# A change to a kernel

A Trainium2 kernel in raw Bass. Each change is traced through the code before it is run; then its result is given, and at the end why.

## The inputs

From the reference program:

~~~python
kernel_name = 'mk_hybrid_d1_jaxref_r8_6d8276'
~~~

The reference program's inputs, by name, type and shape:

~~~text
L0_attn_a_x: float32 [4, 1024, 256]
L0_attn_a_W_rvk: float32 [768, 256]
L0_attn_a_W_out: float32 [256, 256]
L0_attn_a_time_decay: float32 [256]
L0_attn_a_time_first: float32 [256]
L0_attn_b_wq: float32 [256, 256]
L0_attn_b_bq: float32 [256]
L0_attn_b_wk: float32 [256, 256]
L0_attn_b_bk: float32 [256]
L0_attn_b_wv: float32 [256, 256]
L0_attn_b_bv: float32 [256]
L0_attn_b_wg: float32 [256, 256]
L0_attn_b_bg: float32 [256]
L0_attn_b_wo: float32 [256, 256]
L0_attn_b_bo: float32 [256]
L0_attn_b_gn_w: float32 [256]
L0_attn_b_gn_b: float32 [256]
L0_attn_b_gamma: float32 [16]
L0_ffn_router_w: float32 [256, 64]
L0_ffn_router_bias: float32 [64]
L0_ffn_wg: float32 [64, 256, 64]
L0_ffn_wu: float32 [64, 256, 64]
L0_ffn_wd: float32 [64, 64, 256]
L0_ffn_swg: float32 [2, 256, 256]
L0_ffn_swu: float32 [2, 256, 256]
L0_ffn_swd: float32 [2, 256, 256]
~~~

## The kernel

This version passes the check below. Parts that the changes do not touch are left out, as marked.

~~~python
from contextlib import ExitStack
import concourse.bass as bass
from concourse import mybir
P = 128
F32 = mybir.dt.float32
BF16 = mybir.dt.bfloat16
I32 = mybir.dt.int32
U32 = mybir.dt.uint32
ALU = mybir.AluOpType
ACT = mybir.ActivationFunctionType
AX_X = mybir.AxisListType.X
EPS = 1e-5
class Arena:
    def __init__(self, tensor, floats):
        self.tensor, self.floats, self.at = tensor, floats, 0
# ... lines 16 to 32 left out
    def __init__(self, nc, ctx, phase):
        self.nc, self.phase, self.known = nc, phase, {}
        ctx.callback(self.release)
# ... lines 36 to 42 left out
class Chain:
    def __init__(self, engine, sem, per_turn=0, turn=0, before=0):
        self.engine, self.sem, self.n = engine, sem, 0
        self.base = per_turn * turn + before
    def step(self, instruction):
        self.n += 1
        instruction.then_inc(self.sem, 1)
    def settled(self):
        self.engine.wait_ge(self.sem, self.base + self.n)
    def link(self, instruction):
        self.step(instruction)
        self.settled()
# ... lines 55 to 58 left out
def time_mix(nc, k, x, w_rvk, w_out, time_decay, time_first):
    B, T, C = x.shape
    TB = T // P
    CH = C // P
    N = 512
    BLK = N // P
    HALVES = B * T // N
    UNITS = HALVES * CH
    RING = 4
    R_MIN = 36.0
    assert T == 2 * N and CH == 2 and BLK == 4 and 2 * C == N
    arena = k.arena
    arena.at = 0
# ... lines 72 to 75 left out
    first = arena.take(CH)
# ... lines 77 to 79 left out
    stats = arena.take(HALVES, BLK, 6)
    moments = arena.take(HALVES, BLK, 2)
    rstd = arena.take(HALVES, BLK)
    offset = arena.take(HALVES, BLK)
    xn = arena.take(2, BLK, C)
    xnt = arena.take(2, CH, N)
# ... lines 86 to 103 left out
        sem = Sems(nc, ctx, "mix")
        rkv = [[ctx.enter_context(nc.psum_tensor(f"mix_{g}{c}", [P, N], F32)) for g in "kvr"] for c in range(2)]
        banks = [ctx.enter_context(nc.psum_tensor(f"mix_{g}", [P, N], F32)) for g in ("tp", "op")]
# ... lines 107 to 140 left out
                    act.wait_ge(sem("tp_full"), CH * g + c + 1)
# ... lines 142 to 172 left out
            def normalise(g):
                act.wait_ge(sem("rstd_ready"), g + 1)
                if g >= 2:
                    act.wait_ge(sem("tp_full"), CH * (g - 1))
                for j in range(BLK):
                    act.activation(xn[:, g % 2, j, :], k.res[:, BLK * g + j, :], ACT.Identity,
                                   bias=offset[:, g, j:j + 1], scale=rstd[:, g, j:j + 1]).then_inc(sem("xn_ready"), 1)
# ... lines 180 to 207 left out
                    last.then_inc(sem("tp_full"), 1)
# ... lines 209 to 249 left out
            def power(g):
                pool.wait_ge(sem("var_ready"), g + 1)
                steps.link(pool.tensor_tensor(rstd[:, g], rstd[:, g], k.minus_half[:, 0:BLK], ALU.pow))
                pool.tensor_tensor(offset[:, g], offset[:, g], rstd[:, g], ALU.mult).then_inc(sem("rstd_ready"), 1)
# ... lines 254 to 269 left out
            steps = Chain(dve, sem("steps"))
# ... lines 271 to 288 left out
                dve.sem_inc(sem("var_ready"), 1)
# ... lines 290 to 306 left out
                dve.wait_ge(sem("steps"), steps.n - 1)
# ... lines 308 to 340 left out
class Slots:
    TAIL = 8
    NOWHERE = 32768
    def __init__(self, nc, tokens, width, experts, choices):
        self.tiles = tokens * choices // P + experts
        self.pairs = tokens * choices
        assert self.pairs <= self.NOWHERE
        self.x = nc.dram_tensor("slots_x", (self.tiles * P, width + self.TAIL), F32, kind="Internal").ap()
        self.y = nc.dram_tensor("slots_y", (self.tiles * P, width), F32, kind="Internal").ap()
        self.y_of = nc.dram_tensor("pairs_y", (self.pairs, width), F32, kind="Internal").ap()
        self.expert = nc.dram_tensor("slots_expert", (self.tiles,), I32, kind="Internal").ap()
class Choices:
    def __init__(self, k, sem, ring, transfers, first=0):
        self.k, self.sem, self.ring, self.transfers, self.first = k, sem, ring, transfers, first
        self.G, self.K = ring.shape[1], ring.shape[2]
    def free(self, engine, t):
        if t - self.first >= self.G:
            engine.wait_ge(self.sem("added"), 2 * self.K * ((t - self.first - self.G) // 2 + 1))
    def gather(self, pool, t, apart=False):
# ... lines 360 to 369 left out
    def load(self, sp, t):
        self.free(sp, t)
        rows = self.k.slots.y_of.rearrange("(t p i) d -> t p i d", p=P, i=self.K)
        sp.dma_start(self.ring[:, t % self.G], rows[t]).then_inc(self.sem(f"in{t % self.G}_0"), 16)
# ... lines 374 to 376 left out
    def add_part(self, dve, pair, turn, place, i):
        k = self.k
        for j in range(2):
# ... lines 380 to 383 left out
            else:
                dve.wait_ge(self.sem("added"), 2 * self.K * (pair - self.first // 2) + 2 * i + j - 1)
            tile = one_tile(k.res, 2 * pair + j)
            weight = k.gate[:, bass.ds(2 * pair + j, 1), i:i + 1].rearrange("p o i -> p (o i)")
            dve.scalar_tensor_tensor(tile, self.ring[:, place + j, i, :], weight, tile, ALU.mult, ALU.add)\
# ... lines 389 to 395 stand in the diff
    K = 4
    KH = D // P
    BLK = 4
    N = BLK * P
    NB = NT // BLK
    SH = sw_d.shape[0] // P
    NX = k.slots.tiles
    slots = k.slots
# ... lines 404 to 406 left out
    W = x_slots.shape[1]
    arena = k.arena
    arena.at = 0
    TRING, LRING, HRING = 4, 3, SH + 2
    xn = arena.take(NT, W)
# ... lines 412 to 414 left out
    chosen = arena.take(BLK * E // 2).bitcast(BF16)
    biased = arena.take(BLK, E)
    place = arena.take(BLK, E)
    newer = arena.take(BLK, E)
    picked = arena.take(BLK * K, E)
    ends = arena.take(NB, E)
    hot = [arena.take(BLK * K * E // 2).bitcast(BF16).rearrange("p (t e) -> p t e", e=E) for _ in range(LRING)]
    logit = [arena.take(BLK, E) for _ in range(LRING)]
    xnt = [arena.take(KH, N)]
    assert arena.at <= E * D
    wd = arena.take(E, D, at=0)
    arena.at = E * D
    wgu = arena.take(KH, E, 2 * F)
    slot, gate = k.slot, k.gate
    expert_row = arena.take(NX).bitcast(I32)
    at_experts = arena.at
    rstd = arena.take(NB, BLK)
    offset = arena.take(NB, BLK)
    if FFN_LATER:
        at_experts = arena.at
    count = arena.take(2, E)
    over = arena.take(E).bitcast(I32)
    rows = arena.take(2, E).bitcast(I32)
    fresh = arena.take(E)
    since = arena.take(E)
    shift = arena.take(E)
    place_of = arena.take(E)
    rows_of = arena.take(E)
    moved = arena.take(E)
    slot_f = arena.take(BLK * K)
    row = arena.take(BLK * K).bitcast(I32)
    within = arena.take(BLK * K).bitcast(I32)
    odd = arena.take(BLK * K).bitcast(I32)
# ... lines 448 to 453 left out
    rw = arena.take(KH, E)
    bias = arena.take(E)
    stats = arena.take(BLK, 6)
    moments = arena.take(NB, BLK, 2)
    best = arena.take(BLK, 8)
    which = arena.take(BLK, 8).bitcast(U32)
    choices_of = arena.take(BLK, K)
# ... lines 461 to 467 stand in the diff
    xin = arena.take(XRING, 2, W)
    xt = arena.take(XTRING, 2 * KH * P)
# ... lines 470 to 481 left out
    G = 8
    if sum_tiles:
        arena.at = 0
        chosen_y = arena.take(G, K, D)
# ... lines 486 to 488 left out
        late_xnt = arena.take(2, KH * N).rearrange("p r (h n) -> p r h n", n=N)
        GRING, LATE_HRING = 3, 2 * SH
# ... lines 491 to 496 stand in the diff
    assert 1 <= FB < NB - AHEAD + 2
    with ExitStack() as ctx:
        sem = Sems(nc, ctx, phase)
        wide = [ctx.enter_context(nc.psum_tensor(f"{phase}_wide{i}", [P, 2, N], F32)) for i in range(2)]
        narrow = [ctx.enter_context(nc.psum_tensor(f"{phase}_narrow{i}", [P, N], F32)) for i in range(4)]
        tp = narrow[0][:, :]
        down_ps = narrow[1][:, :].rearrange("p (j d) -> p j d", d=D)
        lg = narrow[2][:, 0:BLK * E].rearrange("p (j e) -> p j e", e=E)
        ranks = narrow[3][:, :].rearrange("p (j e) -> p j e", e=E)
# ... lines 506 to 509 left out
        handed = {"slots": sem("slots_handed"), "y": sem("y_handed")}
# ... lines 511 to 515 left out
        def route_sync(sp):
            sp.dma_start(rw, router_w.rearrange("(h p) n -> p h n", p=P)).then_inc(sem("rw"), 16)
            sp.dma_start(bias, router_bias.rearrange("(o e) -> o e", o=1).to_broadcast([P, E])).then_inc(sem("bias"), 16)
# ... lines 519 to 524 left out
            for n in range(NB):
                if n == NB - 2:
# ... lines 527 to 530 left out
                    sp.dma_start(expert_row[0:1], slots.expert.rearrange("(o n) -> o n", o=1)).then_inc(sem("expert_in"), 16)
                if n == NB - 1:
                    sp.wait_ge(sem("gu_full"), SH * FB)
                    load_down(XN_END // D, SGU_END // D)
                    sp.wait_ge(sem("picks_done"), NB)
                    load_down(SGU_END // D, E)
                if n < NB - 1:
                    sp.wait_ge(sem(f"landed{n}"), LANDED)
                    load_down(BLK * n * W // D, BLK * (n + 1) * W // D)
            sp.wait_ge(sem("expert_in"), 16)
            sp.wait_ge(sem("wgu"), 16)
            hand_over(sp, "slots")
        def route_tensor(pe):
            def transposes(n, h):
                pe.wait_ge(sem("xn_done"), BLK * (n + 1))
# ... lines 546 to 550 left out
                last.then_inc(sem("tp_full"), 1)
            def logits(n):
                pe.wait_ge(sem("tp_read"), KH * (n + 1))
                if n:
                    pe.wait_ge(sem("lg_copied"), n)
# ... lines 556 to 559 left out
                last.then_inc(sem("lg_full"), 1)
            def rank(n):
                pe.wait_ge(sem("chosen_ready"), n + 1)
                if n:
                    pe.wait_ge(sem("ranks_read"), n)
# ... lines 565 to 571 left out
                last.then_inc(sem("ranked"), 1)
# ... lines 573 to 592 left out
            pe.wait_ge(k.const_ready, k.CONSTS)
# ... lines 594 to 603 stand in the diff
            pe.wait_ge(sem("shared_w"), 32)
# ... lines 605 to 627 left out
            pe.wait_ge(sem("tp_full"), KH * NB)
            pe.wait_ge(sem("lg_full"), NB)
            pe.wait_ge(sem("ranked"), NB)
            pe.wait_ge(sem("gu_full"), SH * FB)
            pe.wait_ge(sem("down_full"), 2 * FB)
            hand_over(pe, "slots")
        def route_scalar(act):
# ... lines 635 to 643 stand in the diff
                    if n - TRING < FB:
                        act.wait_ge(sem("gu_full"), SH * (n - TRING + 1))
                    act.wait_ge(sem("lg_full"), n - TRING + 1)
                act.activation(xnt[n % TRING][:, h, :], tp_of(n, h)[:, :], ACT.Copy).then_inc(sem("tp_read"), 1)
            def keep_logits(n):
                act.wait_ge(sem("lg_biased"), n + 1)
                if n >= LRING:
                    act.wait_ge(sem("picks_done"), n - LRING + 1)
                act.activation(logit[n % LRING], lg[:, :, :], ACT.Copy).then_inc(sem("lg_copied"), 1)
            def silu(n, j):
                q = SH * n + j
                act.wait_ge(sem("gu_full"), q + 1)
# ... lines 656 to 666 stand in the diff
            keep_transposes(2, 0)
            keep_transposes(2, 1)
# ... lines 669 to 692 left out
            act.wait_ge(sem("xn_done"), BLK * NB)
            act.wait_ge(sem("tp_read"), KH * NB)
            act.wait_ge(sem("lg_copied"), NB)
# ... lines 696 to 698 left out
        def route_gpsimd(pool):
            pool.iota(tile_no[0:NX // 2], [[P, 2]], base=0, channel_multiplier=2 * P,
                      allow_small_or_imprecise_dtypes=True).then_inc(sem("tables"), 1)
            powers = Chain(pool, sem("power_steps"))
            def power(first, end):
                pool.wait_ge(sem("var_ready"), end)
                powers.link(pool.tensor_tensor(rstd[:, first:end], rstd[:, first:end],
                                               k.minus_half[:, 0:BLK * (end - first)].rearrange("p (n j) -> p n j", j=BLK),
                                               ALU.pow))
                pool.tensor_tensor(offset[:, first:end], offset[:, first:end], rstd[:, first:end], ALU.mult)\
                    .then_inc(sem("moments_ready"), end - first)
            if scatters:
                pool.iota(xn[:, :, D + K:D + 2 * K], [[K * P, NT], [1, K]], base=-slots.NOWHERE, channel_multiplier=K,
# ... lines 712 to 720 stand in the diff
                pool.wait_ge(sem("xn_done"), BLK * (n + 1))
                pool.wait_ge(sem("slots_ready"), n + 2 if n else 1)
                for j in range(BLK):
                    if n == 0 and j == BLK // 2:
                        pool.wait_ge(sem("slots_ready"), 2)
                    t = BLK * n + j
                    for i in range(K):
# ... lines 728 to 735 stand in the diff
            steps = Chain(dve, sem("steps"))
            def statistics(n):
# ... lines 738 to 745 left out
                dve.sem_inc(sem("var_ready"), 1)
            def normalise_first(first):
                dve.wait_ge(sem("moments_ready"), 1)
                for j in range(first, BLK):
                    dve.tensor_scalar(xn[:, j, 0:D], k.res[:, j, :], rstd[:, 0, j:j + 1], offset[:, 0, j:j + 1],
                                      ALU.mult, ALU.add).then_inc(sem("xn_done"), 1)
            def choose(n):
                hots = hot[n % LRING]
# ... lines 754 to 760 stand in the diff
                for j in range(BLK):
                    steps.step(dve.max(best[:, j, :], biased[:, j, :]))
# ... lines 763 to 766 left out
                choice = xn[:, BLK * n:BLK * (n + 1), D:D + K] if scatters else choices_of
# ... lines 768 to 774 left out
                dve.sem_inc(sem("chosen_ready"), 1)
            def slots_of(n):
                now, old = n % 2, (n + 1) % 2
                dve.wait_ge(sem("ranked"), n + 1)
# ... lines 779 to 786 left out
                dve.sem_inc(sem("ranks_read"), 1)
# ... lines 788 to 817 left out
                    dve.sem_inc(sem("slots_ready"), 1)
# ... lines 819 to 825 left out
                dve.wait_ge(sem("lg_copied"), n + 1)
# ... lines 827 to 830 left out
                dve.sem_inc(sem("picks_done"), 1)
            def multiply(n, j):
                q = SH * n + j
                dve.wait_ge(sem("sg_ready"), q + 1)
                if q >= HRING:
                    dve.wait_ge(sem("down_full"), 2 * ((q - HRING) // SH + 1))
                dve.tensor_tensor(sht[:, q % HRING, :], sg[:, q % 2, :], up_ps[q % 2][:, :], ALU.mult)\
                    .then_inc(sem("sht_ready"), 1)
# ... lines 839 to 842 left out
            def name_pages():
# ... lines 844 to 847 left out
                for j in range(2):
                    steps.link(dve.tensor_scalar(passed, every_end[0:HALF], tile_no[0:HALF, j:j + 1], None, ALU.is_le))
                    steps.link(dve.tensor_reduce(tile_expert[0:HALF, j:j + 1], passed, AX_X, ALU.add))
# ... lines 851 to 874 stand in the diff
                    add_down(n - 1, 1)
                multiply(n, 2)
# ... lines 877 to 922 left out
            def load(n):
                if n >= XRING:
                    sp.wait_ge(exp_sem("xt_full"), n - XRING + 1)
                    if scatters:
                        sp.wait_ge(exp_sem("targets"), (n - XRING) // 2 + 1)
                sp.dma_start(xin[:, n % XRING], x_v[n]).then_inc(exp_sem(f"x_in{n % XRING}"), 16)
# ... lines 929 to 1132 left out
        choices = Choices(k, sum_sem, chosen_y, 1) if sum_tiles else None
# ... lines 1134 to 1147 left out
                sp.wait_ge(sum_sem("added"), 2 * K * PAIRS * (n + 1))
# ... lines 1149 to 1151 left out
            def transposes(m, h):
                pe.wait_ge(sum_sem("xn_done"), m + 1)
                if m or h:
                    pe.wait_ge(sum_sem("tp_read"), KH * m + h)
                for j in range(BLK):
                    last = pe.transpose(tp[:, j * P:(j + 1) * P], late_xn[:, m, j, h * P:(h + 1) * P], k.ident[:, :])
                last.then_inc(sum_sem("tp_full"), 1)
# ... lines 1159 to 1201 left out
            def normalise(m):
                n = FB + m
                for j in range(BLK):
                    last = act.activation(late_xn[:, m, j, :], k.res[:, BLK * n + j, :], ACT.Identity,
                                          bias=offset[:, n, j:j + 1], scale=rstd[:, n, j:j + 1])
                last.then_inc(sum_sem("xn_done"), 1)
            def keep_transposes(m, h):
                act.wait_ge(sum_sem("tp_full"), KH * m + h + 1)
                if m >= 2:
                    act.wait_ge(sum_sem("gu_full"), SH * (m - 1))
                act.activation(late_xnt[:, m % 2, h, :], tp[:, :], ACT.Copy).then_inc(sum_sem("tp_read"), 1)
# ... lines 1213 to 1240 left out
            def multiply(q):
                dve.wait_ge(sum_sem("sg_ready"), q + 1)
                if q >= LATE_HRING:
                    dve.wait_ge(sum_sem("down_full"), 2 * ((q - LATE_HRING) // SH + 1))
                dve.tensor_tensor(late_sht[:, q % LATE_HRING, :], late_sg[:, q % GRING, :], late_up_ps[q % GRING][:, :], ALU.mult)\
                    .then_inc(sum_sem("sht_ready"), 1)
# ... lines 1247 to 1288 left out
        def _(dve):
            route_vector(dve)
# ... lines 1291 to 1297 stand in the diff
    HEADS = gamma.shape[0]
    DH = D // HEADS
    CH = D // P
    HC = HEADS // CH
    GR = 4
    BLK = 4
    N = BLK * P
    T = TB * P
    H = TB // BLK
    COUNT = float(T * DH)
# ... lines 1308 to 1313 stand in the diff
    bias_t = arena.take(3, CH)
# ... lines 1315 to 1323 left out
    stats = arena.take(BLK, 6)
    moments = arena.take(BLK, 2)
    rstd = arena.take(BLK)
    offset = arena.take(BLK)
    xn = arena.take(TB, D)
    xnt = arena.take(H, CH, N)
# ... lines 1330 to 1333 left out
    qm = arena.take(CH, 2, T)
# ... lines 1335 to 1340 stand in the diff
    masked = arena.take(2, GR, 4 * P)
    turned = arena.take(GR, CH, 2, P, at=masked_at)
    reverse = arena.take(P, at=masked_at + GR * 4 * P)
# ... lines 1344 to 1351 stand in the diff
    sums = arena.take(2, CH)
    row_parts = arena.take(CH, TB)
# ... lines 1354 to 1362 stand in the diff
    LQ = SH * LATE
    assert LATE == 2 and 2 * SH * P == T
# ... lines 1365 to 1371 left out
    assert len(late_sht) == LQ
# ... lines 1373 to 1378 stand in the diff
        tp, rt = bank("tp"), bank("rt")
        pj = [bank(f"pj{i}") for i in range(2)]
        sc = [bank(f"sc{g}") for g in range(GR)]
# ... lines 1382 to 1406 left out
        def _(sp):
# ... lines 1408 to 1413 left out
                         allow_slow_non_contiguous=True).then_inc(sem("gamma"), 16)
            sp.dma_start(late_sd, sw_d.rearrange("(j p) n -> p j n", p=P)).then_inc(sem("late_d_w"), 16)
            for h in range(CH):
                sp.dma_start(wqk[:, h], w_qk[h * P:(h + 1) * P]).then_inc(sem("w_qk"), 16)
            column(bias_t[:, 0], b_q, sem("w_qk"))
            column(bias_t[:, 1], b_k, sem("w_qk"))
            for h in range(CH):
                sp.dma_start(wvg[:, h], w_vg[h * P:(h + 1) * P]).then_inc(sem("w_vg"), 16)
            column(bias_t[:, 2], b_vg[D:2 * D], sem("w_vg"))
            rows(bias_v, b_vg[0:D], D, sem("w_vg"))
            sp.wait_ge(sem("powers"), 1)
# ... lines 1425 to 1435 left out
            sp.dma_start(wo, w_o.rearrange("(h p) n -> p h n", p=P)).then_inc(sem("w_o"), 16)
# ... lines 1437 to 1442 stand in the diff
                pe.wait_ge(sem("late_xn"), m + 1)
# ... lines 1444 to 1476 left out
                    last.then_inc(sem("tp_full") if c == 0 else sem("tx_full"), 1)
# ... lines 1478 to 1524 left out
                    last.then_inc(sem("tp_full"), 1)
# ... lines 1526 to 1528 left out
                                pe.wait_ge(sem("sc_read"), GR * (TB * b + j) + g + 1)
# ... lines 1530 to 1575 left out
            pe.wait_ge(sem("w_qk"), 16 * LOADS)
# ... lines 1577 to 1579 left out
            pe.wait_ge(sem("w_vg"), 16 * LOADS)
# ... lines 1581 to 1586 left out
            pe.wait_ge(sem("reverse"), 2)
            pe.wait_ge(sem("w_o"), 16 * LOADS)
# ... lines 1589 to 1607 stand in the diff
            output(B - 1, last_one=True)
        @block.scalar
        def _(act):
            act.preload_act_table(ACT.Silu)
            def late_normalise(m):
                n = first_late + m
                for j in range(BLK):
                    last = act.activation(late_xn[:, m, j, :], k.res[:, BLK * n + j, :], ACT.Identity,
                                          bias=late_offset[:, n, j:j + 1], scale=late_rstd[:, n, j:j + 1])
# ... lines 1617 to 1635 left out
                act.wait_ge(sem("tp_full"), tp_project(b, h, first) + 1)
# ... lines 1637 to 1658 left out
                act.wait_ge(sem("tp_full"), tp_chunks(b) + j + 1)
# ... lines 1660 to 1666 left out
            def chunks(b):
                for j in range(TB):
                    keep_keys(b, j)
                    if j:
# ... lines 1671 to 1676 stand in the diff
            def squares(b):
                act.wait_ge(sem("mean_ready"), b + 1)
                for c in range(CH):
                    act.activation(square[:, c, :], ret[:, c, :], ACT.Square, bias=minus_mean[:, c:c + 1],
                                   accum_out=sums[:, 1, c:c + 1]).then_inc(sem("squared"), 1)
# ... lines 1682 to 1691 left out
            act.wait_ge(sem("w_qk"), 16 * LOADS)
            add_bias(0, 0, range(2 * CH))
            normalise(0, 1)
            act.wait_ge(sem("w_vg"), 16 * LOADS)
# ... lines 1696 to 1698 left out
            for g in range(GR):
                act.wait_ge(sem("decay_turned"), g + 1)
                act.activation(decay[:, g].rearrange("p c q n -> p (c q n)"), sc[g][:, :], ACT.Copy)\
                    .then_inc(sem("decay_ready"), 1)
# ... lines 1703 to 1708 stand in the diff
                add_bias(b + 1, 1, range(3))
# ... lines 1710 to 1720 left out
        def _(pool):
            powers_made = Chain(pool, sem("power_steps"))
            def layernorm_power(n):
                pool.wait_ge(sem("var_ready"), n + 1)
# ... lines 1725 to 1763 left out
            def gather(b, tiles):
                for t in tiles:
                    choices.gather(pool, TB * b + t, apart=b > 0)
# ... lines 1767 to 1782 left out
            pool.wait_ge(sem("w_o"), 16 * LOADS)
            add_output_bias(0)
            gather(1, [4, 5])
            for b in range(B - 1):
# ... lines 1787 to 1796 stand in the diff
                    decay_k(b + 1, h)
                    decay_q(b + 1, h)
# ... lines 1799 to 1804 stand in the diff
            dve.sem_inc(sem("tp_read"), 1)
            dve.sem_inc(sem("rt_read"), 1)
            dve.sem_inc(sem("up_read"), 1)
            dve.sem_inc(sem("pjv_read"), 2)
            def statistics(b, h):
# ... lines 1810 to 1823 left out
                dve.sem_inc(sem("var_ready"), 1)
# ... lines 1825 to 1852 left out
                                      ALU.mult).then_inc(sem("sc_read"), 1)
                dve.wait_ge(sem("sc_read"), GR + GR * (TB * b + j + 1))
# ... lines 1855 to 1871 left out
            def mean(b):
                dve.wait_ge(sem("rt_full"), RT_TURN * b + TB + 1)
                dve.tensor_scalar(minus_mean, rt[:, 0:CH], -1.0 / COUNT, None, ALU.mult).then_inc(sem("rt_read"), 1)
                dve.wait_ge(sem("rt_read"), 1 + RT_TURN * b + TB + 1)
                dve.sem_inc(sem("mean_ready"), 1)
            def variance(b):
                dve.wait_ge(sem("rt_full"), RT_TURN * b + TB + 2)
                dve.tensor_scalar(group_scale, rt[:, 0:CH], 1.0 / COUNT, EPS, ALU.mult, ALU.add)\
                    .then_inc(sem("rt_read"), 1)
                dve.wait_ge(sem("rt_read"), 1 + RT_TURN * b + TB + 2)
                dve.sem_inc(sem("group_var"), 1)
# ... lines 1883 to 1906 left out
            def output(b):
                dve.wait_ge(sem("bias_added"), b + 1)
                for i in range(TB // 2):
                    dve.wait_ge(sem("rt_full"), RT_TURN * b + TB + 2 + i + 1)
                    tiles = k.res[:, bass.ds(TB * b + 2 * i, 2), :]
                    dve.tensor_tensor(tiles, tiles, outs[i % 2][:, :].rearrange("p (j d) -> p j d", d=D), ALU.add)\
                        .then_inc(sem("rt_read"), 1)
            c = Chain(dve, sem("setup"))
            dve.wait_ge(sem("gamma"), 16)
# ... lines 1916 to 1959 left out
            dve.sem_inc(sem("sc_read"), GR)
            dve.wait_ge(sem("decay"), 16 * 4 * CH)
            dve.wait_ge(sem("blocks"), 3)
            def chunks(b):
# ... lines 1964 to 1986 stand in the diff
            variance(B - 1)
# ... lines 1988 to 1993 stand in the diff
        def sb(name, shape, dt):
            return ctx.enter_context(nc.sbuf_tensor(name, shape, dt))
# ... lines 1996 to 2021 left out
    def make_constants(self, pool):
# ... lines 2023 to 2037 left out
        pool.sem_inc(self.const_ready, self.CONSTS - 2)
def program(nc, x, w_rvk, w_out, time_decay, time_first, w_qk, w_vg, w_o, b_q, b_k, b_vg, b_o, gn_w, gn_b, gamma,
            router_w, router_bias, w_gu, w_d, sw_gu, sw_d, out):
    with ExitStack() as ctx:
# ... lines 2042 to 2049 stand in the diff
    from concourse.bass_utils import run_bass_kernel_spmd
    a, b, f = "L0_attn_a_", "L0_attn_b_", "L0_ffn_"
    g = {n: np.asarray(v) for n, v in inputs.items()}
    D = g[a + "x"].shape[-1]
# ... lines 2054 to 2085 left out
~~~

## The check

Each version is built for the chip and then run in the instruction-level simulator with its race detector on. The run must end, and the outputs must be finite and agree with the reference within bounds. A version can fail by a data race, a semaphore race, a deadlock, NaN or inf, wrong values, a read of memory that it has not written, or a refusal by the build. The simulator fills memory that was never written with NaN and refuses most reads of bytes that still belong to an earlier tile.

## Change 1, to the kernel above

~~~diff
--- before.py
+++ after.py
@@ -389,7 +389,7 @@
                 .then_inc(self.sem("added"), 1)
     def settled(self, dve, pairs):
         dve.wait_ge(self.sem("added"), 2 * self.K * (pairs - self.first // 2))
-def experts(nc, k, phase, turn, scatters, early, sum_tiles, router_w, router_bias, w_gu, w_d, sw_gu, sw_d, out=None):
+def experts(nc, k, phase, turn, scatters, early, sum_tiles, router_w, router_bias, w_gu, w_d, sw_gu, sw_d, out=None, first=None):
     NT, D = k.res.shape[1], k.res.shape[2]
     E = router_w.shape[1]
     F = w_d.shape[1]
@@ -461,7 +461,7 @@
     xnt += [arena.take(KH, N) for _ in range(TRING - 1)]
     sg = arena.take(2, N)
     sht = arena.take(HRING, N)
-    assert arena.at <= k.ZERO_AT
+    assert arena.at <= (first.TOP if first else k.ZERO_AT)
     arena.at = at_experts
     XRING, XTRING, YRING, RING = (8, 2, 4, 8) if scatters else (5, 3, 4, 8)
     HTRING = 3 if scatters else 4
@@ -491,6 +491,11 @@
         late_sg = arena.take(GRING, N)
         late_sht = arena.take(LATE_HRING, N)
         assert arena.at <= E * D + 2 * KH * E * F
+    if first:
+        ends, count, rows = first.ends, first.count, first.rows
+        place_of, rows_of, shift = first.place_of, first.rows_of, first.shift
+    SEEN = first.BLOCKS if first else 0
+    DONE = 1 if first else 0
     AHEAD = 3
     LANDED = 16 * BLK * K
     WD_LOADS = NB + 2
@@ -594,10 +599,16 @@
             transposes(0, 0)
             transposes(0, 1)
             pe.wait_ge(sem("rw"), 16)
-            logits(0)
-            transposes(1, 0)
-            transposes(1, 1)
-            rank(0)
+            if first:
+                pe.sem_inc(sem("lg_full"), 1)
+                pe.sem_inc(sem("ranked"), 1)
+                transposes(1, 0)
+                transposes(1, 1)
+            else:
+                logits(0)
+                transposes(1, 0)
+                transposes(1, 1)
+                rank(0)
             logits(1)
             transposes(2, 0)
             transposes(2, 1)
@@ -635,9 +646,10 @@
             act.preload_act_table(ACT.Silu)
             def normalise(n, tiles=BLK):
                 act.wait_ge(sem("moments_ready"), n + 1)
+                shifts, scales = (first.offset, first.rstd) if n < SEEN else (offset, rstd)
                 for j in range(tiles):
                     act.activation(xn[:, BLK * n + j, 0:D], k.res[:, BLK * n + j, :], ACT.Identity,
-                                   bias=offset[:, n, j:j + 1], scale=rstd[:, n, j:j + 1]).then_inc(sem("xn_done"), 1)
+                                   bias=shifts[:, n, j:j + 1], scale=scales[:, n, j:j + 1]).then_inc(sem("xn_done"), 1)
             def keep_transposes(n, h):
                 act.wait_ge(sem("tp_full"), KH * n + h + 1)
                 if n >= TRING:
@@ -656,11 +668,17 @@
                 if q >= 2:
                     act.wait_ge(sem("sht_ready"), q - 1)
                 act.activation(sg[:, q % 2, :], gate_ps[q % 2][:, :], ACT.Silu).then_inc(sem("sg_ready"), 1)
-            normalise(0, 2)
-            keep_transposes(0, 0)
-            keep_transposes(0, 1)
-            normalise(1)
-            keep_logits(0)
+            if first:
+                act.sem_inc(sem("xn_done"), BLK * first.ROWS)
+                act.sem_inc(sem("lg_copied"), 1)
+                keep_transposes(0, 0)
+                keep_transposes(0, 1)
+            else:
+                normalise(0, 2)
+                keep_transposes(0, 0)
+                keep_transposes(0, 1)
+                normalise(1)
+                keep_logits(0)
             keep_transposes(1, 0)
             keep_transposes(1, 1)
             normalise(2)
@@ -712,9 +730,12 @@
                           allow_small_or_imprecise_dtypes=True).then_inc(sem("tables"), 1)
             else:
                 pool.memset(xn[:, :, D:W], 0.0).then_inc(sem("tables"), 1)
-            power(0, 1)
-            power(1, 2)
-            power(2, 5)
+            if first:
+                pool.sem_inc(sem("moments_ready"), SEEN)
+            else:
+                power(0, 1)
+                power(1, 2)
+                power(2, 5)
             pool.wait_ge(k.slots_zeroed, 16 * k.ZEROINGS)
             pool.wait_ge(sem("tables"), 2)
             for n in range(NB):
@@ -728,8 +749,10 @@
                         pool.indirect_dma_start(out=x_slots, in_=xn[:, t, :], in_offset=None,
                                                 out_offset=bass.IndirectOffsetOnAxis(ap=slot[:, t, i:i + 1], axis=0))\
                             .then_inc(sem(f"landed{n}"), 16)
-                if n == 1:
-                    power(5, 8)
+                if n == 0 and first:
+                    power(SEEN, NB)
+                if n == 1 and not first:
+                    power(5, NB)
             pool.wait_ge(sem("moments_ready"), NB)
             hand_over(pool, "slots")
         def route_vector(dve):
@@ -754,7 +777,7 @@
                 by_choice = hots.rearrange("p (t i) e -> p t i e", i=K)
                 sums = chosen.rearrange("p (t e) -> p t e", e=E)
                 dve.wait_ge(sem("lg_full"), n + 1)
-                if n == 0:
+                if n == DONE:
                     dve.wait_ge(sem("bias"), 16)
                 steps.link(dve.tensor_tensor(biased, lg[:, :, :], bias.unsqueeze(1).to_broadcast([P, BLK, E]), ALU.add))
                 dve.sem_inc(sem("lg_biased"), 1)
@@ -851,24 +874,41 @@
                 steps.link(dve.tensor_copy(tile_expert_i[0:HALF], tile_expert[0:HALF]))
                 steps.link(dve.tensor_scalar(tile_expert_i[0:HALF], tile_expert_i[0:HALF], E - 1, None, ALU.bitwise_and))
                 dve.sem_inc(sem("tile_expert"), 1)
-            statistics(0)
-            statistics(1)
-            normalise_first(2)
-            for n in range(2, 5):
-                statistics(n)
-            choose(0)
-            slots_of(0)
-            statistics(5)
-            choose(1)
-            slots_of(1)
-            multiply(0, 0)
-            choose(2)
-            pick_gates(0)
-            multiply(0, 1)
-            slots_of(2)
-            pick_gates(1)
-            statistics(6)
-            statistics(7)
+            if first:
+                dve.sem_inc(sem("var_ready"), SEEN)
+                dve.sem_inc(sem("lg_biased"), 1)
+                dve.sem_inc(sem("ranks_read"), 1)
+                dve.sem_inc(sem("chosen_ready"), 1)
+                dve.sem_inc(sem("picks_done"), 1)
+                dve.sem_inc(sem("slots_ready"), 2)
+                for n in range(SEEN, NB):
+                    statistics(n)
+                choose(1)
+                slots_of(1)
+                multiply(0, 0)
+                choose(2)
+                multiply(0, 1)
+                slots_of(2)
+                pick_gates(1)
+            else:
+                statistics(0)
+                statistics(1)
+                normalise_first(2)
+                for n in range(2, 5):
+                    statistics(n)
+                choose(0)
+                slots_of(0)
+                statistics(5)
+                choose(1)
+                slots_of(1)
+                multiply(0, 0)
+                choose(2)
+                pick_gates(0)
+                multiply(0, 1)
+                slots_of(2)
+                pick_gates(1)
+                statistics(6)
+                statistics(7)
             for n in range(FB):
                 a = n + AHEAD
                 if n:
@@ -1291,7 +1331,159 @@
             experts_vector(dve)
             if sum_tiles:
                 sum_vector(dve)
-def retention(nc, k, w_qk, w_vg, w_o, b_q, b_k, b_vg, b_o, gn_w, gn_b, gamma, sw_gu, sw_d, batches):
+class FirstBlock:
+    BLOCKS, ROWS = 4, 2
+    def __init__(self, k, sem, experts, router_w, router_bias):
+        arena, self.k, self.sem = k.arena, k, sem
+        self.router_w, self.router_bias = router_w, router_bias
+        self.D = k.res.shape[2]
+        self.BLK, self.K, self.E = 4, k.gate.shape[2], experts
+        BLK, K, E = self.BLK, self.K, self.E
+        KH, NB = self.D // P, k.res.shape[1] // BLK
+        W = self.D + k.slots.TAIL
+        here = arena.at
+        arena.at = arena.floats - (NB + 8) * E - 192
+        self.TOP = arena.at
+        self.ends = arena.take(NB, E)
+        self.count = arena.take(2, E)
+        self.rows = arena.take(2, E).bitcast(I32)
+        self.place_of = arena.take(E)
+        self.rows_of = arena.take(E)
+        self.shift = arena.take(E)
+        self.stats = arena.take(BLK, 6)
+        self.moments = arena.take(self.BLOCKS, BLK, 2)
+        self.rstd = arena.take(self.BLOCKS, BLK)
+        self.offset = arena.take(self.BLOCKS, BLK)
+        arena.at = 0
+        self.xn = arena.take(BLK * self.ROWS, W)
+        self.rw = arena.take(KH, E)
+        self.bias = arena.take(E)
+        self.xnt = arena.take(KH, BLK * P)
+        self.biased = arena.take(BLK, E)
+        self.best = arena.take(BLK, 8)
+        self.which = arena.take(BLK, 8).bitcast(U32)
+        self.chosen = arena.take(BLK * E // 2).bitcast(BF16)
+        self.slot_f = arena.take(BLK * K)
+        self.row = arena.take(BLK * K).bitcast(I32)
+        self.within = arena.take(BLK * K).bitcast(I32)
+        self.odd = arena.take(BLK * K).bitcast(I32)
+        self.over = arena.take(E).bitcast(I32)
+        self.EARLY_END = arena.at
+        arena.at = 4 * K * self.D
+        self.place = arena.take(BLK, E)
+        self.picked = arena.take(BLK * K, E)
+        self.hot = arena.take(BLK * K * E // 2).bitcast(BF16).rearrange("p (t e) -> p t e", e=E)
+        arena.at = here
+    def load(self, sp):
+        sp.dma_start(self.rw, self.router_w.rearrange("(h p) n -> p h n", p=P)).then_inc(self.sem("first_w"), 16)
+        sp.dma_start(self.bias, self.router_bias.rearrange("(o e) -> o e", o=1).to_broadcast([P, self.E]))\
+            .then_inc(self.sem("first_w"), 16)
+    def statistics(self, dve, steps, n):
+        for j in range(self.BLK):
+            steps.step(dve.bn_stats(self.stats[:, j, :], self.k.res[:, self.BLK * n + j, :]))
+        steps.settled()
+        for j in range(self.BLK):
+            steps.step(dve.bn_aggr(self.moments[:, n, j], self.stats[:, j, :]))
+        steps.settled()
+        steps.step(dve.tensor_scalar(self.rstd[:, n], self.moments[:, n, :, 1], EPS, None, ALU.add))
+        steps.link(dve.tensor_scalar(self.offset[:, n], self.moments[:, n, :, 0], -1.0, None, ALU.mult))
+        dve.sem_inc(self.sem("first_var"), 1)
+    def power(self, pool, powers, first, end):
+        pool.wait_ge(self.sem("first_var"), end)
+        here = self.rstd[:, first:end]
+        powers.link(pool.tensor_tensor(here, here, self.k.minus_half[:, 0:self.BLK * (end - first)]
+                                       .rearrange("p (n j) -> p n j", j=self.BLK), ALU.pow))
+        pool.tensor_tensor(self.offset[:, first:end], self.offset[:, first:end], here, ALU.mult)\
+            .then_inc(self.sem("first_rstd"), end - first)
+    def normalise(self, act, t):
+        n, j = t // self.BLK, t % self.BLK
+        act.wait_ge(self.sem("first_rstd"), n + 1)
+        act.activation(self.xn[:, t, 0:self.D], self.k.res[:, t, :], ACT.Identity, bias=self.offset[:, n, j:j + 1],
+                       scale=self.rstd[:, n, j:j + 1]).then_inc(self.sem("first_xn"), 1)
+    def transposes(self, pe, banks):
+        pe.wait_ge(self.sem("first_xn"), self.BLK)
+        for h, bank in enumerate(banks):
+            for j in range(self.BLK):
+                last = pe.transpose(bank[:, j * P:(j + 1) * P], self.xn[:, j, h * P:(h + 1) * P], self.k.ident[:, :])
+            last.then_inc(self.sem("first_tp"), 1)
+    def keep_transposes(self, act, banks):
+        for h, bank in enumerate(banks):
+            act.wait_ge(self.sem("first_tp"), h + 1)
+            act.activation(self.xnt[:, h, :], bank[:, :], ACT.Copy).then_inc(self.sem("first_xnt"), 1)
+    def logits(self, pe, bank):
+        pe.wait_ge(self.sem("first_w"), 32)
+        pe.wait_ge(self.sem("first_xnt"), 2)
+        for j in range(self.BLK):
+            for h in range(2):
+                last = pe.matmul(bank[:, j * self.E:(j + 1) * self.E], self.xnt[:, h, j * P:(j + 1) * P], self.rw[:, h, :],
+                                 start=h == 0, stop=h == 1)
+        last.then_inc(self.sem("first_lg"), 1)
+    def choose(self, dve, steps, bank):
+        BLK, K, E = self.BLK, self.K, self.E
+        by_choice = self.hot.rearrange("p (t i) e -> p t i e", i=K)
+        sums = self.chosen.rearrange("p (t e) -> p t e", e=E)
+        lg = bank[:, 0:BLK * E].rearrange("p (j e) -> p j e", e=E)
+        dve.wait_ge(self.sem("first_w"), 32)
+        dve.wait_ge(self.sem("first_lg"), 1)
+        steps.link(dve.tensor_tensor(self.biased, lg, self.bias.unsqueeze(1).to_broadcast([P, BLK, E]), ALU.add))
+        for j in range(BLK):
+            steps.step(dve.max(self.best[:, j, :], self.biased[:, j, :]))
+        steps.settled()
+        for j in range(BLK):
+            steps.step(dve.max_index(self.which[:, j, :], self.best[:, j, :], self.biased[:, j, :]))
+        steps.settled()
+        choice = self.xn[:, 0:BLK, self.D:self.D + K]
+        steps.link(dve.tensor_copy(choice, self.which[:, :, 0:K]))
+        steps.link(dve.tensor_tensor(by_choice, self.k.iota64[:, 0:E].unsqueeze(1).unsqueeze(1).to_broadcast([P, BLK, K, E]),
+                                     choice.unsqueeze(3).to_broadcast([P, BLK, K, E]), ALU.is_equal))
+        steps.link(dve.tensor_tensor(sums, by_choice[:, :, 0, :], by_choice[:, :, 1, :], ALU.add))
+        for i in range(2, K):
+            steps.link(dve.tensor_tensor(sums, sums, by_choice[:, :, i, :], ALU.add))
+        dve.sem_inc(self.sem("first_chosen"), 1)
+    def rank(self, pe, bank):
+        BLK, E = self.BLK, self.E
+        ranks = bank[:, :].rearrange("p (j e) -> p j e", e=E)
+        pe.wait_ge(self.sem("first_chosen"), 1)
+        pe.matmul(ranks[:, 0:BLK, :], self.k.tri_bf[:, :], self.chosen[:, :], start=True, stop=False, skip_group_check=True)
+        for back in range(1, BLK):
+            pe.matmul(ranks[:, back:BLK, :], self.k.ones_bf[:, :], self.chosen[:, 0:(BLK - back) * E],
+                      start=False, stop=back == BLK - 1, skip_group_check=True)
+        for j in range(BLK):
+            last = pe.matmul(ranks[:, BLK, :], self.k.ones_bf[:, :], self.chosen[:, j * E:(j + 1) * E],
+                             start=j == 0, stop=j == BLK - 1, skip_group_check=True)
+        last.then_inc(self.sem("first_ranked"), 1)
+    def pick_gates(self, dve, steps, bank):
+        BLK, K, E = self.BLK, self.K, self.E
+        lg = bank[:, 0:BLK * E].rearrange("p (j e) -> p j e", e=E)
+        steps.link(dve.tensor_tensor(self.picked.rearrange("p (t i) e -> p t i e", i=K),
+                                     self.hot.rearrange("p (t i) e -> p t i e", i=K),
+                                     lg.unsqueeze(2).to_broadcast([P, BLK, K, E]), ALU.mult))
+        steps.link(dve.tensor_reduce(self.k.gate[:, 0:BLK, :].rearrange("p t i -> p (t i)"), self.picked, AX_X, ALU.add))
+    def slots_of(self, dve, steps, bank):
+        BLK, K, E = self.BLK, self.K, self.E
+        ranks = bank[:, :].rearrange("p (j e) -> p j e", e=E)
+        by_choice = self.hot.rearrange("p (t i) e -> p t i e", i=K)
+        place, count, rows = self.place, self.count[:, 0], self.rows[:, 0]
+        dve.wait_ge(self.sem("first_ranked"), 1)
+        steps.step(dve.tensor_copy(place, ranks[:, 0:BLK, :]))
+        steps.link(dve.tensor_copy(count, ranks[:, BLK, :]))
+        dve.sem_inc(self.sem("first_read"), 1)
+        steps.link(dve.tensor_scalar(self.over, count, float(P - 1), None, ALU.add))
+        steps.link(dve.tensor_scalar(rows, self.over, -P, None, ALU.bitwise_and))
+        steps.link(dve.tensor_tensor_scan(self.ends[:, 0], self.k.ones_f[:, 0:E], rows, 0.0, ALU.mult, ALU.add))
+        steps.link(dve.tensor_tensor(self.shift, self.ends[:, 0], rows, ALU.subtract))
+        steps.link(dve.tensor_tensor(place, place, self.shift.unsqueeze(1).to_broadcast([P, BLK, E]), ALU.add))
+        steps.link(dve.tensor_tensor(self.picked.rearrange("p (t i) e -> p t i e", i=K), by_choice,
+                                     place.unsqueeze(2).to_broadcast([P, BLK, K, E]), ALU.mult))
+        steps.link(dve.tensor_reduce(self.slot_f, self.picked, AX_X, ALU.add))
+        steps.link(dve.tensor_copy(self.row, self.slot_f))
+        steps.step(dve.tensor_scalar(self.within, self.row, P - 1, None, ALU.bitwise_and))
+        steps.link(dve.tensor_scalar(self.odd, self.row, P.bit_length() - 1, 1, ALU.logical_shift_right, ALU.bitwise_and))
+        steps.link(dve.scalar_tensor_tensor(self.within, self.odd, float(1 - P), self.within, ALU.mult, ALU.add))
+        steps.link(dve.tensor_tensor(self.k.slot[:, 0:BLK, :].rearrange("p t i -> p (t i)"), self.row, self.within, ALU.add))
+        steps.step(dve.tensor_tensor(self.place_of, count, self.shift, ALU.add))
+        steps.link(dve.tensor_tensor(self.rows_of, rows, self.shift, ALU.add))
+def retention(nc, k, w_qk, w_vg, w_o, b_q, b_k, b_vg, b_o, gn_w, gn_b, gamma, sw_gu, sw_d, router_w, router_bias, batches):
     B = batches
     NT, D = k.res.shape[1], k.res.shape[2]
     TB = NT // B
@@ -1308,6 +1500,8 @@
     assert DH * 2 * GR == P and H == 2 and CH == 2
     arena = k.arena
     arena.at = 0
+    G = TB
+    chosen_y = arena.take(G, k.gate.shape[2], D)
     wqk = arena.take(CH, 2 * D)
     wvg = arena.take(CH, 2 * D)
     wo = arena.take(CH, D)
@@ -1335,6 +1529,9 @@
     parity = arena.take(2)
     bias_m = arena.take(CH, 2)
     values = arena.take(TB, HEADS // 2, 3 * DH)
+    state = arena.take(2, CH, P)
+    update_at = arena.at
+    update = arena.take(CH, P)
     gates = arena.take(CH, 2 * T)
     kd = arena.take(2, D)
     masked_at = arena.at
@@ -1344,8 +1541,6 @@
     W = 3 * P + 1
     powers = arena.take(W, at=masked_at + GR * 4 * P + P)
     assert 5 * P + W <= GR * 4 * P
-    state = arena.take(2, CH, P)
-    update = arena.take(CH, P)
     ret_at = arena.at
     ret = arena.take(CH, T)
     square = arena.take(CH, T, at=masked_at)
@@ -1354,9 +1549,8 @@
     minus_mean = arena.take(CH)
     group_scale = arena.take(CH)
     group_shift = arena.take(CH)
-    G = TB
-    chosen_y = arena.take(G, k.gate.shape[2], D)
-    assert arena.at <= arena.floats
+    first = FirstBlock(k, None, router_w.shape[1], router_w, router_bias)
+    assert arena.at <= first.TOP and first.EARLY_END <= 4 * k.gate.shape[2] * D
     first_late, late_rstd, late_offset = k.late
     LATE = NT // BLK - first_late
     SH = sw_d.shape[0] // P
@@ -1373,6 +1567,7 @@
     powers_dram = nc.dram_tensor("gamma_powers", (HEADS, W), F32, kind="Internal").ap()
     with ExitStack() as ctx:
         sem = Sems(nc, ctx, "ret")
+        first.sem = sem
         choices = Choices(k, sem, chosen_y, k.gate.shape[2])
         def bank(name):
             return ctx.enter_context(nc.psum_tensor(f"ret_{name}", [P, N], F32))
@@ -1437,6 +1632,8 @@
             column(gnw, gn_w, sem("w_o"))
             column(gnb, gn_b, sem("w_o"))
             rows(bias_o, b_o, D, sem("w_o"))
+            sp.wait_ge(sem("added"), 2 * choices.K * (TB // 2 * (B - 1) + BLK // 2))
+            first.load(sp)
         @block.tensor
         def _(pe):
             def late_transposes(m):
@@ -1589,19 +1786,30 @@
             for g in range(GR):
                 pe.matmul(sc[g][:, :], reverse, turned[:, g].rearrange("p c q n -> p (c q n)"), start=True, stop=True)\
                     .then_inc(sem("decay_turned"), 1)
-            with pe.Fori(0, B - 1) as b:
+            for b in range(B - 1):
+                ending = b == B - 2
                 chunks(b)
                 transpose_x(b + 1, 0)
+                if ending:
+                    pe.wait_ge(sem("sc_read"), GR + GR * TB * (b + 1))
+                    first.transposes(pe, sc[1:3])
                 pe.wait_ge(sem("rt_read"), RT_TURN * b + TB + 1)
                 pe.wait_ge(sem("up_read"), 1 + UP_TURN * (b + 1))
-                project(b + 1, 0, range(2 * CH))
+                project(b + 1, 0, range(CH))
+                if ending:
+                    first.logits(pe, sc[1])
+                project(b + 1, 0, range(CH, 2 * CH))
                 group_sum(b, 0)
                 project(b + 1, 0, range(2 * CH, PJ_USES))
+                if ending:
+                    first.rank(pe, sc[2])
                 transpose_x(b + 1, 1)
                 project(b + 1, 1, range(5))
                 group_sum(b, 1)
                 project(b + 1, 1, range(5, PJ_USES))
                 output(b)
+            pe.wait_ge(sem("first_picked"), 1)
+            pe.wait_ge(sem("first_read"), 1)
             chunks(B - 1)
             group_sum(B - 1, 0)
             group_sum(B - 1, 1)
@@ -1671,6 +1879,10 @@
                         keep_output(b, j - 1)
                     if j == 2 and b + 1 < B:
                         normalise(b + 1, 0)
+                    if b == B - 2 and j >= TB // 2:
+                        act.wait_ge(sem("added"), 2 * choices.K * (TB // 2 * (B - 1) + BLK // 2))
+                        first.normalise(act, 2 * j - TB)
+                        first.normalise(act, 2 * j - TB + 1)
                 keep_output(b, TB - 1)
                 act.wait_ge(sem("rt_read"), 1 + RT_TURN * b + TB)
                 act.sem_inc(sem("ret_kept"), 1)
@@ -1703,6 +1915,8 @@
             for b in range(B - 1):
                 chunks(b)
                 copy_xt(b + 1, 0)
+                if b == B - 2:
+                    first.keep_transposes(act, sc[1:3])
                 add_bias(b + 1, 0, range(PJ_T))
                 normalise(b + 1, 1)
                 copy_xt(b + 1, 1)
@@ -1787,10 +2001,10 @@
                 more = b + 2 < B
                 gather(b + 1, [6, 7])
                 if more:
-                    gather(b + 2, range(4))
+                    gather(b + 2, range(4 if b else 2))
                 layernorm_power(H * (b + 1) + 1)
                 if more:
-                    gather(b + 2, [4, 5])
+                    gather(b + 2, range(4 if b else 2, 6))
                 group_power(b)
                 pool.wait_ge(sem("gated"), CH * (b + 1))
                 for h in range(H):
@@ -1799,6 +2013,10 @@
                 if more:
                     layernorm_power(H * (b + 2))
                 add_output_bias(b + 1)
+                if b == B - 3:
+                    first.power(pool, powers_made, 0, 2)
+                if b == B - 2:
+                    first.power(pool, powers_made, 2, 4)
             group_power(B - 1)
         @block.vector
         def _(dve):
@@ -1964,23 +2182,41 @@
                 for j in range(TB):
                     chunk(b, j)
             dve.wait_ge(sem("w_o"), 16 * LOADS)
+            looking = Chain(dve, sem("first_steps"))
             for b in range(B - 1):
                 chunks(b)
                 sum_rows(b)
                 add_choices(b + 1, 2)
                 add_choices(b + 1, 3)
-                mean(b)
-                statistics(b + 1, 1)
-                keep_values(b + 1, 0)
-                if b + 2 < B:
+                if b == B - 2:
+                    statistics(b + 1, 1)
+                    first.choose(dve, looking, sc[1])
+                    mean(b)
+                    keep_values(b + 1, 0)
+                    first.pick_gates(dve, looking, sc[1])
+                    dve.sem_inc(sem("first_picked"), 1)
+                    first.slots_of(dve, looking, sc[2])
+                    variance(b)
+                    gate(b)
+                    keep_values(b + 1, 1)
+                    first.statistics(dve, looking, 2)
+                    first.statistics(dve, looking, 3)
+                    output(b)
+                else:
+                    mean(b)
+                    statistics(b + 1, 1)
+                    if b == B - 3:
+                        first.statistics(dve, looking, 0)
+                    keep_values(b + 1, 0)
                     add_choices(b + 2, 0)
                     add_choices(b + 2, 1)
-                variance(b)
-                gate(b)
-                keep_values(b + 1, 1)
-                if b + 2 < B:
+                    if b == B - 3:
+                        first.statistics(dve, looking, 1)
+                    variance(b)
+                    gate(b)
+                    keep_values(b + 1, 1)
                     statistics(b + 2, 0)
-                output(b)
+                    output(b)
             chunks(B - 1)
             sum_rows(B - 1)
             mean(B - 1)
@@ -1988,6 +2224,7 @@
             gate_last(B - 1)
             output(B - 1)
             dve.wait_ge(sem("rt_read"), 1 + RT_TURN * B)
+    return first
 class Kept:
     CONSTS = 7
     def __init__(self, nc, ctx):
@@ -2042,8 +2279,8 @@
         k = Kept(nc, ctx)
         time_mix(nc, k, x, w_rvk, w_out, time_decay, time_first)
         experts(nc, k, "moe1", 1, False, 6, 0, router_w, router_bias, w_gu, w_d, sw_gu, sw_d)
-        retention(nc, k, w_qk, w_vg, w_o, b_q, b_k, b_vg, b_o, gn_w, gn_b, gamma, sw_gu, sw_d, x.shape[0])
-        experts(nc, k, "moe2", 2, True, 6, k.res.shape[1], router_w, router_bias, w_gu, w_d, sw_gu, sw_d, out=out)
+        first = retention(nc, k, w_qk, w_vg, w_o, b_q, b_k, b_vg, b_o, gn_w, gn_b, gamma, sw_gu, sw_d, router_w, router_bias, x.shape[0])
+        experts(nc, k, "moe2", 2, True, 6, k.res.shape[1], router_w, router_bias, w_gu, w_d, sw_gu, sw_d, out=out, first=first)
 def kernel(**inputs):
     import numpy as np
     import concourse.bacc as bacc
~~~

### Trace

1. The diff, hunk by hunk.
- `experts`: new argument `first`. The routing assert is bounded by `first.TOP`. `ends, count, rows, place_of, rows_of, shift` are rebound. `SEEN`=4 and `DONE`=1.
- PE routing (moe2): `logits(0)` and `rank(0)` go; `lg_full` and `ranked` are raised by hand.
- ACT routing: block 0 and 1 normalising goes; `xn_done` += 8 and `lg_copied` += 1. Blocks below 4 read `first.rstd/offset`.
- Pool routing: `moments_ready` += 4; `power(4,8)` follows block 0's scatters.
- DVE routing: the bias wait moves to n=1; five semaphores are raised by hand, `slots_ready` by 2; `choose(0)`, `slots_of(0)`, `pick_gates(0)` go.
- `FirstBlock`: new buffers at 0, at 4*K*D and at the arena top.
- `retention`: `chosen_y` moves to 0, `state/update` move, and PE's loop is unrolled. `sc[1]`, `sc[2]` and `first_*` semaphores are used at b=B-2. Gathers are split differently.
- `program`: passes `first` on.

2. Sizes. The old `power(5, 8)` gives NB=8, so B=4, TB=8, NT=32, with E=64, D=256, K=4, W=264. Top region: ends 512, count 128, rows 128, three of 64, stats 24, moments 32, rstd 16, offset 16, in all 1048 of the 1216 floats reserved. Early region: 2112+128+64+1024+256+32+32+128+64+64 = 3904, under 4096. Late region: 256+1024+512 from 4096, inside `chosen_y` (8192). Both fit.

3. Can ACT hang in `chunks(2)` on `added`? The value is 8*(4*3+2)=112. `Choices(k, sem, chosen_y, k.gate.shape[2])` sets `transfers`=4 and leaves `first`=0, so 112 means pairs 0 to 13, tiles 0 to 27. `add_choices(3,0)` and `(3,1)` run at b=1, so the wait can be met. Ring places 0 to 3 are then finished with, and the last gathers (28 to 31) use places 4 to 7. DVE writes the late region only after adding those. Closed by the value 112.

4. Is the new gather order a hang? At b=0 the pool gathers tiles 16, 17, then waits in `layernorm_power(3)`, then gathers 18 to 21. DVE reaches `statistics(1,1)` before `add_choices(2,1)`, so tiles 18 and 19 are issued in time. At b=1, `range(4)` then 4, 5 matches the old order.

5. First-block statistics. Blocks 0 and 1 (tiles 0 to 7) are read at b=1, after `output(0)`; blocks 2 and 3 are read at b=2, after `output(1)`. The pool's `power(0,2)` waits for `first_var` 2, raised by both b=1 calls. ACT normalises tiles 2j-8, which is 0,1 at j=4 and 6,7 at j=7. These match `ROWS`=2.

6. PSUM at b=2. PE waits `sc_read` >= 4+4*8*3=100, DVE's own value after the last chunk, before transposing into `sc[1]` and `sc[2]`. `logits` overwrites `sc[1]` after `first_xnt` 2; `rank` overwrites `sc[2]` after `first_chosen`, which follows it. In `rank`, the count group's start comes after the first group is finished, so clearing the bank's bits harms nothing. `first_picked` and `first_read` guard `chunks(3)`. Which bank `outs` aliases is left out.

7. Progress at b=2. DVE: `choose` needs `first_lg`, which PE raises after two projections. PE's `rank` needs `first_chosen`, raised before `keep_values(3,0)`, so a projection waiting on DVE can still be released. `slots_of` comes after `keep_values`. No cycle among the printed lines.

8. `k.gate[:, 0:4]` and `k.slot[:, 0:4]` are overwritten after all of DVE's adds. Tiles 0 to 3 were gathered and added long before. Slot arithmetic: r=256q+w gives 256q+2w, and r=256q+128+w gives 256q+2w+1, the paired layout.

9. `power(SEEN, NB)` reads `minus_half[:, 0:16]`, where the widest earlier slice was 12. The width of `minus_half` is left out, so this stays open. The positions of the late FFN buffers are left out too.

10. moe2 counts. `transposes(0)` needs `xn_done` 4 and finds 8. `normalise(2)` needs `moments_ready` 3 and finds 4. `logits(1)` needs `lg_copied` 1. `rank(1)` needs `ranks_read` 1 and `chosen_ready` 2. Pool n=1 needs `slots_ready` 3, which is 2 plus `slots_of(1)`. `keep_logits(3)` needs `picks_done` 1. All are met. `xn` starts at 0 in both phases, so rows 0 to 7 persist.

11. Which order disappeared with the block 0 work? The old block 0 scatter waited for `slots_ready`, raised in `slots_of(0)` after `dve.wait_ge(sem("ranked"), n + 1)`, raised by PE's `rank(0)`, which PE issued after `transposes(0, 0)` and `transposes(0, 1)`. Matmuls complete in program order by the Trainium skill's TensorE page, so landing of block 0 implied that PE had read `xn` rows 0 to 3.

12. The new chain for block 0. Pool waits `xn_done` >= 4, raised by ACT's bare `sem_inc` of 8, and `slots_ready` 1 then 2, raised by DVE's bare `sem_inc` of 2. It also waits `slots_zeroed` and `tables`, for zeroing and table setup. None of the printed producers follows a PE transpose. The scatters only read `xn`, and 16 of them bring `landed0` to 256=`LANDED`.

13. What does `landed0` release? SP runs `sp.wait_ge(sem(f"landed{n}"), LANDED)` and `load_down(BLK * n * W // D, BLK * (n + 1) * W // D)`, which at n=0 is `load_down(0, 4)`. `wd = arena.take(E, D, at=0)`, so rows 0 to 3 are floats 0 to 1023. `xn` rows 0 to 3 are floats 0 to 1055. PE's `transposes(0, h)` reads exactly that storage, columns 0 to 255 of each row.

14. Does another line order the two? SP's `gu_full` wait stands under `n == NB - 1`, far later. The remaining lines before the loop (519 to 524) and PE's opening lines are left out; what prints shows no SP wait on `tp_full` or `tp_read`. PE's transposes may even be delayed while the scatters proceed. The weights could land over block 0's normalised rows before PE reads them. On a typical schedule PE would be first, since a scatter has a fixed cost of about 2 us by the skill's DMA page, so values might come out right; the order is still missing.

15. Block 1 as a contrast: `landed1` needs `slots_ready` 3, hence `slots_of(1)`, `ranked` 2 and PE's `rank(1)`, which follows `transposes(1, *)`. Blocks 2 onward keep the same chain. Only block 0 lost it.

16. Weighing. The retention side closes on its printed waits. The widest `minus_half` slice and the bank aliases are unseen and only possible faults. The first fault supported by printed lines is the unordered pair in moe2: PE reading `xn` rows 0 to 3 against SP's DMA write of `wd` rows 0 to 3. A race detector should report it whatever the timing. The forecast is a data race.

Verdict before the run: it fails with a data race (chance of passing: 23 in 100).

### Result

The version failed with a data race.

~~~text
RaceCondition: Single-core race (core 0)
WRITE(arena) without proper synchronization with prior op READ(arena) which is PE instruction #2925, but this WRITE is only synchronized with PE instructions through #2924. The current op is SDMA packets on HWDGE queue of SP (qSPDynamicHW) engines 0,1,2,3,4,5,6,7,8,9,10,11,12,13,14,15 (#298 on engine 0).
Prior Instruction I-16053 :  PE Matmult wait:S[moe2_xn_done]>=4 out=[dt.float32@moe2_narrow0_set:[[512, 128], [1, 128]]] in=[dt.float32@ident_set:[[128, 128], [1, 128]], dt.float32@arena_set:[[44288, 128], [1, 128]]] start_tensor_calc=True stop_tensor_calc=True is_transpose=True tile_size=(128, 128) tile_position=(0, 0) 
Current Instruction I-15668 :  SP DMACopy wait:S[moe2_landed0]>=256 out=[dt.float32@arena_set:[[44288, 64], [256, 4], [1, 256]]] in=[dt.float32@w_d_set:[[256, 64], [16384, 4], [1, 256]]] queue=qSPDynamicHW mode=Copy oob_is_err=True cce_op=AluOpType.bypass single_packet=False ant_dge_precooked=False  update:S[wd_in]+=16
~~~

## Trying a fix

Steps 11 to 14 found it. The message's READ, I-16053, is a PE transpose behind `moe2_xn_done` >= 4; its WRITE, I-15668, is `load_down(0, 4)` behind `moe2_landed0` >= 256. SP must also wait for block 0's transposes, `tp_full` at KH.

~~~diff
--- before.py
+++ after.py
@@ -541,4 +541,6 @@
                     load_down(SGU_END // D, E)
                 if n < NB - 1:
+                    if n == 0 and first:
+                        sp.wait_ge(sem("tp_full"), KH)
                     sp.wait_ge(sem(f"landed{n}"), LANDED)
                     load_down(BLK * n * W // D, BLK * (n + 1) * W // D)
~~~

The second `tp_full` increment sits on the last transpose of `transposes(0, 1)`, so all block 0 reads precede the write. Later increments come from PE in order, hence no semaphore race. PE's two calls need `xn_done`, which is not behind this load, so no deadlock shows. Row 4, which overlaps tile 3's tail, follows on SP as well. What remains is a hidden fault in moe2, with many lines left out. Chance of passing: 83 in 100.

The patched version passed the check.

The run confirms the added SP wait in the simulator only; the patched version was not run on a chip. The patch cures the fault, since the count comes from the transposes themselves, and gives up only the overlap of the first `wd` load with them. Pool could instead hold block 0's scatters until the same count.

## Why change 1 failed

The rule, from the code and the Trainium skill's architecture page, is that engines synchronise only through semaphores. Before the change, block 0's scatters waited for `slots_ready` from `slots_of(0)`, hence for `rank(0)`, which PE issued after both block 0 transposes. A chip could be harmed: a late PE would transpose weights. PE would usually be earlier (likely, not run).

The trace in hindsight. The forecast of the trace was right. Steps 11 to 13 decided it. Step 14 rested on left-out SP and PE lines; the message settles that no wait there ordered the pair.

Step 13 has one false phrase, "reads exactly that storage". Rows of 264 floats put row 3's columns 0 to 255 at floats 792 to 1047, so the last 24 floats read lie beyond the write's end at 1023, and the 8 tail floats of rows 0 to 2 are written but not transposed. The message also shows the write covering 64 partitions and the transpose reading 128. The overlap stands.

Step 1 gives five semaphores raised by hand on DVE. The diff shows six, counting `slots_ready`: `var_ready`, `lg_biased`, `ranks_read`, `chosen_ready`, `picks_done` and `slots_ready`. The forecast does not rest on that count.

Step 9's `minus_half` width and step 6's bank alias were open; the patched version keeps both and passes the simulator.

To carry over. When a change replaces a block's work by bare `sem_inc` calls, follow every wait on those semaphores, and the waits that depend on it in turn (here `landed0`), and check whether a later access to the same storage, here the `wd` load over `xn`, relied on the removed chain to prove that another engine had finished with it.
